# A change to a kernel

A Trainium2 kernel in raw Bass. Each change is traced through the code before it is run; then its result is given, and at the end why.

## The inputs

From the reference program:

~~~python
kernel_name = 'mk_audio_tower_d1_tok_audfeat1024_r4_4cb25a'
~~~

The reference program's inputs, by name, type and shape:

~~~text
x: float32 [32, 375, 256]
L0_tok_Wv: float32 [256, 256]
L0_tok_bv: float32 [256]
L0_tok_Wo: float32 [256, 256]
L0_tok_bo: float32 [256]
L0_tok_decay_w: float32 [32]
L0_attn_wq: float32 [256, 256]
L0_attn_bq: float32 [256]
L0_attn_wk: float32 [256, 256]
L0_attn_bk: float32 [256]
L0_attn_wv: float32 [256, 256]
L0_attn_bv: float32 [256]
L0_attn_wo: float32 [256, 256]
L0_attn_bo: float32 [256]
L0_ffn_router_w: float32 [256, 16]
L0_ffn_wg_r: float32 [16, 256, 64]
L0_ffn_wu_r: float32 [16, 256, 64]
L0_ffn_wd_r: float32 [16, 64, 256]
L0_ffn_wg_s: float32 [2, 256, 128]
L0_ffn_wu_s: float32 [2, 256, 128]
L0_ffn_wd_s: float32 [2, 128, 256]
~~~

## The kernel

This version passes the check below. Parts that the changes do not touch are left out, as marked.

~~~python
from contextlib import ExitStack
import concourse.bass as bass
from concourse import mybir
F32 = mybir.dt.float32
F32R = mybir.dt.float32r
BF16 = mybir.dt.bfloat16
I32 = mybir.dt.int32
U32 = mybir.dt.uint32
ALU = mybir.AluOpType
ACT = mybir.ActivationFunctionType
AX = mybir.AxisListType
P = 128
BANK = 512
# ... lines 14 to 19 left out
        self.S = self.S_in + 1
# ... lines 21 to 23 left out
        self.NT = -(-self.S // P)
        self.T = [min(P, self.S - P * t) for t in range(self.NT)]
# ... lines 26 to 34 left out
def wait_alone(eng, semaphore, value, passed):
    eng.wait_ge(semaphore, value)
    eng.sem_inc(passed, 1)
# ... lines 38 to 54 left out
def attention_phase(nc, sem, sh, front, experts, h2_dram, x_sorted, y_sorted, pages_cleared,
                    x, tok_Wv, tok_bv, tok_Wo, tok_bo, decay_w, wq, bq, wk, bk, wv, bv, wo, bo):
    S, D, NT, T, B = sh.S, sh.D, sh.NT, sh.T, sh.B
    BAND = P + sh.TAPS
    GROUPS, UNITS = 4, 7
# ... lines 60 to 63 left out
    with ExitStack() as ctx:
        def sb(name, shape, dt=F32):
            return ctx.enter_context(nc.sbuf_tensor(name, shape, dt))
        bank = [ctx.enter_context(nc.psum_tensor(f"bank{i}", [P, BANK], F32)) for i in range(8)]
        bank_max, bank_exp = bank[0:2], bank[2:4]
        bank_pv = bank[4:6]
        bank_dense = bank[6:8]
        ident = sb("ident", [P, P])
# ... lines 72 to 89 left out
        hid = [sb(f"hid{p}", [P, NT, D]) for p in range(2)]
        resid = [sb(f"resid{p}", [P, NT, D]) for p in range(2)]
        out_rows = [sb(f"out_rows{p}", [P, NT, D]) for p in range(2)]
        normed = sb("normed", [P, NT, D])
        stats = sb("stats", [P, NT, 6])
# ... lines 95 to 100 stand in the diff
        neg_max = sb("neg_max", [P, NT, 2, 8])
        maxT = [sb(f"maxT_{s}", [8, 2, S], F32R) for s in ("hi", "lo")]
        probs = [sb(f"probs{p}", [P, 4, PW]) for p in range(2)]
        attn_of = [sb(f"attn_of_{e}", [P, S]) for e in ("even", "odd")]
# ... lines 105 to 112 stand in the diff
        rows_loaded = [[sem(f"rows_loaded{p}_{h}") for h in range(2)] for p in range(2)]
        max_loaded = [[sem(f"max_loaded{p}_{h}") for h in range(2)] for p in range(2)]
        stored = [sem(f"stored{p}") for p in range(2)]
        dense_done = sem("dense_done")
        dense_hi = sem("dense_hi")
        dense_read = sem("dense_read")
        moments_done = sem("moments_done")
# ... lines 120 to 125 stand in the diff
        max_taken = sem("max_taken")
        exp_scores = sem("exp_scores")
        exp_done = sem("exp_done")
        probs_masked = sem("probs_masked")
        pv_done = sem("pv_done")
        even_kept = sem("even_kept")
        odd_kept = sem("odd_kept")
# ... lines 133 to 139 stand in the diff
               for i, n in enumerate(("wq", "wk", "wv", "tv", "to"))}
        perm = {n: flat1[:, 512 * i:512 * (i + 1)].rearrange("p (k d) -> p k d", k=2)
                for i, n in enumerate(("wq", "wk"))}
# ... lines 143 to 158 left out
        with nc.Block() as block:
# ... lines 160 to 176 left out
            def _(eng):
# ... lines 178 to 200 left out
            def _(eng):
                eng.memset(row, 0.0).then_inc(row_set, 1)
                eng.memset(ident[:, :], 0.0).then_inc(zeroed, 1)
# ... lines 204 to 216 left out
                                          compare_op=ALU.is_ge, fill=MASKED, base=64 * h,
                                          pattern=[[0, 4], [-1, P]], channel_multiplier=1).then_inc(idents, 1)
                eng.wait_ge(idents, 9)
# ... lines 220 to 225 stand in the diff
                    eng.memset(q_rows[p][:, :, :].bitcast(F32), 0.0)
            @block.tensor
            def _(eng):
# ... lines 229 to 251 left out
            def _(eng):
                chain = [0]
                def link(ins):
                    chain[0] += 1
                    ins.then_inc(v_chain, 1)
                    eng.wait_ge(v_chain, chain[0])
# ... lines 258 to 260 left out
                link(eng.memset(bvb, 1.0))
                for k in range(2):
                    link(eng.tensor_scalar(bvb[:, k, :], bvb[:, k, :], bv_col[:, k:k + 1], decay_sum,
                                           ALU.mult, ALU.mult))
                eng.wait_ge(toT_ps, 1)
# ... lines 266 to 271 stand in the diff
                for j in range(2):
                    link(eng.tensor_copy(w_mix[0][:, j, :], bank[2 + j][:, 0:D]))
                    link(eng.tensor_tensor(w_mix[1][:, j, :], bank[2 + j][:, 0:D], w_mix[0][:, j, :].bitcast(F32),
                                           ALU.subtract))
                link(eng.tensor_tensor(bias_mix[:, :], bank[4][:, 0:D], bo_b, ALU.add))
                eng.wait_ge(qkv_loaded, QKV_LOADS)
                for n, scale in (("wq", sh.HD ** -0.5), ("wk", 1.0)):
                    for e in range(2):
                        for h in range(2):
                            for k in range(2):
                                dst = perm[n][:, k, 128 * e + 64 * h:128 * e + 64 * h + 64]
                                src = raw[n][:, k, 128 * h:128 * h + 128].rearrange("p (j e f) -> p j e f", j=4, e=2)
# ... lines 284 to 286 left out
                            src = bias_row[n][:, 128 * h:128 * h + 128].rearrange("p (j e f) -> p j e f", j=4, e=2)
# ... lines 288 to 290 left out
                eng.sem_inc(bias_set, 1)
# ... lines 292 to 297 left out
                eng.wait_ge(toep_in, 16)
                eng.tensor_copy(band[:, :], toep[:, ::-1])
# ... lines 300 to 306 stand in the diff
                self.real = b + 2 * i if isinstance(i, int) else b
                self.mix = 0 <= self.real + 3 < B
                self.front = 0 <= self.real + 2 < B
                self.maxima = 0 <= self.real + 1 < B
                self.attend = 0 <= self.real < B
                self.finish = 0 <= self.real - 1 < B
                names = self.names(self.real)
                self.dense = {n: first_dense + k for k, n in enumerate(names)}
                self.after = first_dense + len(names)
            @staticmethod
# ... lines 317 to 324 stand in the diff
                n = self.b + stage_shift
                return (n // 2) * per + c + self.i * per
# ... lines 327 to 332 stand in the diff
        def run_steps(eng, step_fn):
            at = 0
# ... lines 335 to 344 left out
            for b in range(LOOP_FROM + 2, LAST - 2 * (LOOPS - 1) + 1):
                s = Step(b, LOOPS - 1, at)
                step_fn(s)
# ... lines 348 to 355 stand in the diff
                def open_bank(st, name):
                    par, k = st.product(name)
                    if st.dense[name] >= 2:
                        eng.wait_ge(dense_read, k - 1)
                    return bank_dense[par]
                def close(ins):
                    ins.then_inc(dense_done, 1)
                def split_product(out, pairs):
                    terms = [(a[i], m[j]) for a, m in pairs for i, j in ((0, 0), (0, 1), (1, 0))]
                    for n, (a, m) in enumerate(terms):
                        last = eng.matmul(out, a, m, start=(n == 0), stop=(n == len(terms) - 1),
                                          skip_group_check=True)
                    return last
                def split_rows(bank_, out, pairs, first):
                    terms = [(a[i], m[j]) for a, m in pairs for i, j in ((0, 0), (0, 1), (1, 0))]
                    for n, (a, m) in enumerate(terms):
                        last = eng.matmul(out, a, m, start=(first and n == 0), stop=(n == len(terms) - 1),
                                          skip_group_check=True)
                    return last
                def conv(st, j):
                    if j == 0:
                        eng.wait_ge(x_loaded[(st.b + 1) % 2], st.turn(3, 32, 32))
                    ps = open_bank(st, f"conv{j}")
                    xs = x_in[(st.b + 1) % 2]
                    for t in range(NT):
                        n = min(BAND, S - t * P)
                        kk = sh.T_in[t]
                        last = eng.matmul(ps[:, t * P:t * P + n], xs[0:kk, t, j * P:(j + 1) * P],
                                          band[0:kk, 0:n], start=(t == 0), stop=(t == NT - 1),
                                          skip_group_check=True)
                    close(last)
                def by_token(st, name, tiles, lhs, rhs):
                    ps = open_bank(st, name)
                    for n, t in enumerate(tiles):
                        tok = slice(t * P, t * P + T[t])
                        last = split_rows(ps, ps[0:T[t], n * D:(n + 1) * D],
                                          [([lhs[0][:, k, tok], lhs[1][:, k, tok]],
                                            [rhs[0][:, k, :], rhs[1][:, k, :]]) for k in range(2)], n == 0)
                    close(last)
                def hid_rows(st, n):
# ... lines 396 to 403 stand in the diff
                        last = eng.transpose(ps[:, t * P:t * P + T[t]], normed[0:T[t], t, j * P:(j + 1) * P],
                                             ident[0:T[t], 0:T[t]])
                    close(last)
                def query_key(st, name, j, w):
                    ps = open_bank(st, f"{name}{j}")
                    if name == "q" and j == 0:
                        par, k = st.product("nT1")
                        eng.wait_ge(dense_read, k + 1)
                    src = nT[st.b % 2]
                    close(split_product(ps[:, 0:S], [([w[0][:, k, j * P:(j + 1) * P], w[1][:, k, j * P:(j + 1) * P]],
                                                      [src[0][:, k, :], src[1][:, k, :]]) for k in range(2)]))
                def values(st, n):
# ... lines 416 to 423 stand in the diff
                                              w_o[:, k, :], start=(m == 0 and k == 0), stop=(k == 1),
                                              skip_group_check=True)
                    close(last)
                def max_T(st, half, shift):
                    ps = open_bank(st, f"maxT{half}")
                    eng.wait_ge(max_taken, st.at(shift, GROUPS * UNITS, 2 * UNITS * (half + 1)))
# ... lines 430 to 439 left out
                def scores_for_max(st, g, u, m):
                    ps = bank_max[(g * UNITS + u) % 2]
# ... lines 442 to 447 left out
                def hide_later_keys(g, u):
                    ps = bank_max[(g * UNITS + u) % 2]
# ... lines 450 to 452 left out
                    for h in range(2):
                        part, first = min(64, d - 64 * h), 64 * h
# ... lines 455 to 465 left out
                def scores_for_exp(st, g, u, m):
                    ps = bank_exp[(g * UNITS + u) % 2]
# ... lines 468 to 489 left out
                def products_with_values(st, g, shift, t):
                    par = (st.b + shift) % 2
                    e = 1 - g % 2
                    if g == 0 and t == 0:
# ... lines 494 to 501 stand in the diff
                                          val[par][0:kk, t, 4 * (g // 2) + j, 32 * e:32 * e + 32],
                                          probs[g % 2][0:kk, j, OFF[t]:OFF[t] + CUT[t]],
                                          start=(t == 0), stop=(t == NT - 1),
                                          tile_position=(0, 32 * j), skip_group_check=True)
                    if t == NT - 1:
                        last.then_inc(pv_done, 1)
                def step(st):
                    for n in range(GROUPS * UNITS):
# ... lines 510 to 514 left out
                        if u == 4:
                            for t in range(NT):
                                if g == 0 and st.finish:
                                    products_with_values(st, 3, -1, t)
                                if g > 0 and st.attend:
                                    products_with_values(st, g - 1, 0, t)
                        if n == 5 and st.attend:
# ... lines 522 to 531 stand in the diff
                            query_key(st, "k", 0, w_k)
# ... lines 533 to 546 stand in the diff
                def take_hi(st, name, dst, rows=P, bias=None):
                    par, k = st.product(name)
                    eng.wait_ge(dense_done, k + 1)
                    src = bank_dense[par][0:rows, 0:S]
                    if bias is None:
                        ins = eng.activation(dst, src, ACT.Copy)
# ... lines 553 to 558 stand in the diff
                        eng.wait_ge(joined, st.at(shift, 2, half))
                    eng.wait_ge(pv_done, st.at(shift, GROUPS, g + 1))
                    eng.activation(sum_of[e][:, :], bank_pv[e][:, 0:S], ACT.Copy, scale=strip_half[:, 1 - e:2 - e])
                    eng.activation(attn_of[e][:, :], bank_pv[e][:, 0:S], ACT.Copy, scale=strip_half[:, e:e + 1])\
                        .then_inc(odd_kept if e else even_kept, 1)
                def exps(st, g, u):
# ... lines 565 to 570 left out
                    first = heads[0]
# ... lines 572 to 580 left out
                def step(st):
                    for n in range(GROUPS * UNITS):
# ... lines 583 to 585 left out
                        if n == 2 and st.attend:
                            clear_pages(st)
                        if n == 5 and st.attend:
# ... lines 589 to 598 stand in the diff
                            for j in range(2):
                                take_hi(st, f"q{j}", q_flat[0][:, j, :], bias=bias_q[:, j:j + 1])
                        if n in (12, 19, 26) and st.attend:
                            keep(st, (12, 19, 26).index(n), 0)
# ... lines 603 to 605 left out
                        if n == 20 and st.maxima:
                            take_hi(st, "maxT0", maxT[0][0:8, 0, :], 8)
                        if st.mix and n == 24:
                            for j in range(2):
                                take_hi(st, f"conv{j}", mixed[0][:, j, :])
# ... lines 611 to 617 stand in the diff
                    eng.wait_ge(dense_hi, st.hi_at + [m for m in HI if m in st.dense].index(name) + 1)
                    src = bank_dense[par][0:rows, 0:S]
                    if bias is None:
                        ins = eng.tensor_tensor(dst, src, hi.bitcast(F32), ALU.subtract)
                    else:
                        ins = eng.scalar_tensor_tensor(out=dst, in0=src, scalar=bias, in1=hi.bitcast(F32),
                                                       op0=ALU.add, op1=ALU.subtract)
                    ins.then_inc(dense_read, 1)
                def maxima(st, g, u):
# ... lines 627 to 631 left out
                    src = bank_max[n % 2][0:T[t], 0:len(heads) * w].rearrange("q (m w) -> q m w", w=w)
                    first = 4 * e + heads[0]
                    dst = neg_max[0:T[t], t, hf, first:first + len(heads)]
                    eng.tensor_reduce(dst, src, AX.X, ALU.max, negate=True).then_inc(max_taken, 1)
                def hid_out(st, n):
# ... lines 637 to 639 left out
                    eng.wait_ge(dense_done, k + 1)
# ... lines 641 to 643 left out
                    last.then_inc(dense_read, 1)
                def norm_stats(st):
                    _, k = st.product("hid1")
                    eng.wait_ge(dense_read, k + 1)
                    for t in range(NT):
                        eng.bn_stats(stats[0:T[t], t, :], hid[st.b % 2][0:T[t], t, :]).then_inc(s_stats, 1)
# ... lines 650 to 661 stand in the diff
                    for m, t in enumerate([(0, 1), (2,)][n]):
                        dst = val[(st.b + 1) % 2][0:T[t], t, :, :].rearrange("k a (q f) -> k a q f", q=4)[:, :, 0::3, :]
                        src = bank_dense[par][0:T[t], m * D:(m + 1) * D].rearrange("k (a e f) -> k a e f", e=2, f=16)
                        b = bias_v[0:T[t], :].rearrange("k (a e f) -> k a e f", e=2, f=16)
                        last = eng.tensor_tensor(dst, src, b, ALU.add)
                    last.then_inc(dense_read, 1)
                def out_sum(st, n):
# ... lines 669 to 672 left out
                    par, k = st.product(f"out{n}")
                    eng.wait_ge(dense_done, k + 1)
                    for m, t in enumerate([(0, 1), (2,)][n]):
                        last = eng.tensor_tensor(out_rows[(st.b - 1) % 2][0:T[t], t, :],
# ... lines 677 to 723 stand in the diff
                            take_lo(st, f"conv{j}", mixed[1][:, j, :], mixed[0][:, j, :])
                hi_count = [0]
                FULL_HI = len(HI)
                def counted(st):
                    st.hi_at = hi_count[0] + st.i * (2 * FULL_HI)
                    step(st)
                    hi_count[0] += len([m for m in HI if m in st.dense])
                run_steps(eng, counted)
# ... lines 732 to 738 stand in the diff
                    eng.affine_select(out=blk, in_=blk, compare_op=ALU.is_ge, fill=0.0, base=0,
                                      pattern=[[0, 4], [1, d]], channel_multiplier=-1).then_inc(probs_masked, 1)
                def norm_scale(st):
# ... lines 742 to 766 stand in the diff
                    eng.wait_ge(dense_read, st.read_before("hid1"))
                    if st.finish:
                        _, k = st.product("out1")
                        eng.wait_ge(dense_read, k + 1)
                    for t in range(NT):
                        eng.tensor_tensor(resid[par][0:T[t], t, :], hid[par][0:T[t], t, :],
                                          bias_o[0:T[t], :], ALU.add).then_inc(resid_done, 1)
                def step(st):
                    if st.front:
# ... lines 776 to 793 stand in the diff
                def load_x(st):
                    for shift in (3, 4, 5) if st.b == FIRST else (5,):
                        if isinstance(st.i, int) and st.b + shift + 2 * st.i >= B:
                            continue
                        par = (st.b + shift) % 2
                        if shift == 5:
                            _, k = st.product("conv1")
                            wait_alone(eng, dense_done, k + 1, passed_sp)
# ... lines 802 to 807 left out
                def rows(st, half):
                    par = st.b % 2
                    if half == 0:
                        _, k = st.product("k1")
                        wait_alone(eng, dense_read, k + 1, passed_sp)
                    if st.attend:
                        eng.wait_ge(exp_done, st.at(0, GROUPS * UNITS, 2 * UNITS * (half + 1)))
                    for flat, dst, order in ((q_flat, q_rows, (0, 0, 1)), (k_flat, k_rows, (0, 1, 0))):
                        for c in range(2):
                            for n, part in enumerate(order):
                                eng.dma_start(dst[par][64 * c + 16 * n:64 * c + 16 * n + 16, 4 * half:4 * half + 4, :]
                                              .bitcast(F32),
                                              flat[part][64 * half:64 * half + 64, c, :].bitcast(F32)
                                              ).then_inc(rows_loaded[par][half], 16)
                    for c in range(2):
                        at, slots = 64 * c + ROWS, slice(4 * half, 4 * half + 4)
                        eng.dma_start(q_rows[par][at:at + 2, slots, :].bitcast(F32),
                                      q_rows[par][at + 2:at + 4, slots, :].bitcast(F32)
                                      ).then_inc(rows_loaded[par][half], 16)
                def max_rows(st, half, shift):
                    par = (st.b + shift) % 2
                    _, k = st.product(f"maxT{half}")
                    eng.wait_ge(dense_read, k + 1)
                    for c in range(2):
                        for part in range(2):
                            row_ = 64 * c + ROWS + part
                            eng.dma_start(q_rows[par][row_:row_ + 1, 4 * half:4 * half + 4, :].bitcast(F32),
                                          maxT[part][4 * c:4 * c + 4, half, :].bitcast(F32)).then_inc(max_loaded[par][half], 16)
                def load_experts(st):
                    for h in range(2):
                        eng.wait_ge(rows_loaded[st.b % 2][h], st.turn(0, 224, 224))
                    eng.wait_ge(dense_read, st.read_before("val1"))
                    experts.load(eng)
                def store(st):
# ... lines 842 to 844 left out
                    _, k = st.product("out1")
                    wait_alone(eng, dense_read, k + 1, passed_sp)
                    eng.dma_start(h2_dram[n, 0:full, :].rearrange("(t p) d -> p t d", p=P),
                                  out_rows[par][:, 0:NT - 1, :]).then_inc(stored[par], 16)
                    eng.dma_start(h2_dram[n, full:, :], out_rows[par][0:T[-1], NT - 1, :]).then_inc(stored[par], 16)
# ... lines 850 to 876 left out
    def at(self, shift, per=1, c=0):
        return (self.b + shift) * per + c + self.i * (self.unroll * per)
    def turn(self, shift, ring, per, c=0):
        return ((self.b + shift) // ring) * per + c + self.i * (self.unroll // ring * per)
def routing_phase(nc, sem, sh, experts, routed, h2_dram, x_sorted, base_dram, route_dram, page_dram):
    D, E, NS = sh.D, sh.E, sh.NS
    TOKENS = sh.B * sh.S
    TILES = 4
    PAGE = sh.PAGE
    GROUPS = -(-TOKENS // (TILES * P))
# ... lines 887 to 899 left out
    with ExitStack() as ctx:
        def sb(name, shape, dt=F32):
            return ctx.enter_context(nc.sbuf_tensor(name, shape, dt))
        bank = [ctx.enter_context(nc.psum_tensor(f"rbank{i}", [P, BANK], F32)) for i in range(8)]
# ... lines 904 to 907 left out
        ident = sb("r_ident", [P, P])
        earlier = sb("earlier", [P, P], BF16)
# ... lines 910 to 916 left out
        normed = [sb(f"r_normed{p}", [P, TILES, D]) for p in range(4)]
        nT = [sb(f"r_normedT{p}", [P, 2, TILES * P]) for p in range(2)]
        stats = sb("r_stats", [P, TILES, 6])
        moments = sb("r_moments", [P, TILES, 2])
        var_eps = sb("r_var_eps", [P, TILES])
        rstd = [sb(f"r_rstd{p}", [P, TILES]) for p in range(2)]
        scaled_mean = sb("scaled_mean", [P, TILES])
        shift_by = [sb(f"shift_by{p}", [P, TILES]) for p in range(2)]
# ... lines 925 to 959 left out
        passed_dve, passed_pool, passed_sp = (sem(f"r_passed_{e}") for e in ("dve", "pool", "sp"))
# ... lines 961 to 971 left out
        rstd_done = sem("r_rstd_done")
        scaled_done = sem("scaled_done")
        shift_done = sem("shift_done")
        normed_done = sem("r_normed_done")
# ... lines 976 to 1007 left out
        with nc.Block() as block:
            @block.tensor
            def _(eng):
                eng.wait_ge(r_consts, 1)
                eng.wait_ge(experts.loaded, experts.LOADS)
                def router(st):
                    src = nT[(st.b + 1) % 2]
# ... lines 1015 to 1022 left out
                def gate_up(st, c):
                    src = nT[st.b % 2]
# ... lines 1025 to 1037 left out
                def normed_T(st):
                    eng.wait_ge(normed_done, st.at(2, 1, 1))
                    for j in range(2):
                        if not st.before(2, 1):
                            eng.wait_ge(nT_done, st.at(2, 2, j - 1))
                        for t in range(tiles(st, 2)):
                            last = eng.transpose(bank_T[j][:, t * P:(t + 1) * P],
                                                 normed[(st.b + 2) % 4][:, t, j * P:(j + 1) * P], ident[:, :])
                        last.then_inc(T_done, 1)
# ... lines 1047 to 1056 left out
                def ranks(st):
# ... lines 1058 to 1063 left out
                    for u in range(n):
                        last = eng.matmul(ps_total, every[:, :], chosen[:, u, :], start=False, stop=(u == n - 1),
                                          skip_group_check=True)
# ... lines 1067 to 1083 left out
            def _(eng):
                routed.load(eng)
                def normalise(st):
                    par = (st.b + 2) % 2
                    eng.wait_ge(shift_done, st.at(2, 1, 1))
                    if not st.before(2, 4):
                        eng.wait_ge(scattered[(st.b + 2) % 4], st.turn(2, 4, 16 * 2 * TILES))
                    for t in range(tiles(st, 2)):
                        last = eng.activation(normed[(st.b + 2) % 4][:, t, :], h2[par][:, t, :], ACT.Identity,
                                              bias=shift_by[par][:, t:t + 1], scale=rstd[par][:, t:t + 1])
                    last.then_inc(normed_done, 1)
                def keep_logits(st):
# ... lines 1096 to 1099 left out
                    eng.activation(logits[:, 0:n, :], ps_logits[:, 0:n, :], ACT.Copy).then_inc(logits_kept, 1)
                def tanh_of(st, c):
# ... lines 1102 to 1105 left out
                    eng.activation(tanh[c][:, 0:n], bank_gate[c][:, 0:n], ACT.Tanh, scale=0.5).then_inc(tanh_done, 1)
                def keep_T(st, j):
                    n = tiles(st, 2) * P
                    eng.wait_ge(T_done, st.at(2, 2, j + 1))
                    eng.activation(nT[st.b % 2][:, j, 0:n], bank_T[j][:, 0:n], ACT.Copy).then_inc(nT_done, 1)
# ... lines 1111 to 1131 left out
            def _(eng):
                routed.clear(eng)
                eng.wait_ge(r_consts, 1)
                def stats_of(st):
                    par = (st.b + 3) % 2
                    if not st.before(3, 1):
                        wait_alone(eng, moments_done, st.at(3), passed_dve)
# ... lines 1139 to 1142 left out
                def moments_of(st):
                    if not st.before(3, 1):
                        eng.wait_ge(shift_done, st.at(3))
                    wait_alone(eng, stats_done, st.at(3, 1, 1), passed_dve)
# ... lines 1147 to 1149 left out
                def gated_of(st, c):
                    n = tiles(st, 0) * P
                    eng.wait_ge(tanh_done, st.at(0, 2, c + 1))
                    eng.scalar_tensor_tensor(out=gated[c][:, 0:n], in0=tanh[c][:, 0:n], scalar=1.0,
                                             in1=bank_gate[c][:, 0:n], op0=ALU.add, op1=ALU.mult).then_inc(gated_done, 1)
                def hidden_of(st, c):
# ... lines 1156 to 1160 left out
                    eng.scalar_tensor_tensor(out=hidden[c][:, 0:n], in0=gated[c][:, 0:n], scalar=0.5,
                                             in1=bank_up[:, 0:n], op0=ALU.mult, op1=ALU.mult).then_inc(hidden_done, 1)
# ... lines 1163 to 1173 left out
                def top_values(st):
                    wait_alone(eng, logits_kept, st.at(1, 1, 1), passed_dve)
# ... lines 1176 to 1178 left out
                def top_experts(st):
                    wait_alone(eng, top_step, st.at(1, TOP, 1), passed_dve)
# ... lines 1181 to 1469 left out
        self.down = [sb(f"w_down_{n}", [P, sh.E, sh.D]) for n in ("first", "second")]
# ... lines 1471 to 1486 left out
def pages_phase(nc, sem, sh, routed, x_sorted, y_sorted, base_dram, route_dram, page_dram, out_rows):
    D, E, MR = sh.D, sh.E, sh.MR
# ... lines 1489 to 1498 left out
    with ExitStack() as ctx:
        def sb(name, shape, dt=F32):
            return ctx.enter_context(nc.sbuf_tensor(name, shape, dt))
        bank = [ctx.enter_context(nc.psum_tensor(f"pbank{i}", [P, BANK], F32)) for i in range(8)]
        bank_T, bank_gu, bank_h, bank_y = bank[0:2], bank[2:4], bank[4], bank[5:7]
        ident = sb("p_ident", [P, P])
# ... lines 1505 to 1515 left out
        first = sb("first", [P, 2, D])
        result = [sb(f"result{p}", [P, 2 * D]) for p in range(2)]
        passed_pool, passed_sp = (sem(f"p_passed_{e}") for e in ("pool", "sp"))
# ... lines 1519 to 1767 left out
def audio_tower(nc, x, tok_Wv, tok_bv, tok_Wo, tok_bo, decay_w, wq, bq, wk, bk, wv, bv, wo, bo,
# ... lines 1769 to 1779 left out
    with ExitStack() as ctx:
        def sem(name):
            return ctx.enter_context(nc.semaphore(name))
        def sb(name, shape, dt=F32):
            return ctx.enter_context(nc.sbuf_tensor(name, shape, dt))
# ... lines 1785 to 1815 left out
~~~

## The check

Each version is built for the chip and then run in the instruction-level simulator with its race detector on. The run must end, and the outputs must be finite and agree with the reference within bounds. A version can fail by a data race, a semaphore race, a deadlock, NaN or inf, wrong values, a read of memory that it has not written, or a refusal by the build. The simulator fills memory that was never written with NaN and refuses most reads of bytes that still belong to an earlier tile.

## Change 1, to the kernel above

~~~diff
--- before.py
+++ after.py
@@ -95,6 +95,8 @@
         moments = sb("moments", [P, NT, 2])
         var_eps = sb("var_eps", [P, NT])
         rstd = sb("rstd", [P, NT])
+        scaled_mean = sb("row_scaled_mean", [P, NT])
+        shift_by = sb("row_shift_by", [P, NT])
         q_rows = [sb(f"q_rows{p}", [P, 8, S], F32R) for p in range(2)]
         k_rows = [sb(f"k_rows{p}", [P, 8, S], F32R) for p in range(2)]
         val = [sb(f"val{p}", [P, NT, 8, 64]) for p in range(2)]
@@ -105,8 +107,9 @@
         sum_of = [sb(f"sum_of_{e}", [P, S]) for e in ("even", "odd")]
         attn_raw = sb("attn_raw", [P, S])
         sums_swapped = sb("sums_swapped", [P, S])
-        sums = sb("sums", [P, S])
-        recip = sb("recip", [P, S])
+        pick = sb("pick", [P, 4, 2])
+        recip = sb("recip", [P, NT, 8])
+        recip_wide = sb("recip_wide", [P, NT, P])
         attnT = sb("attnT", [P, 2, S])
         passed_dve, passed_pool, passed_sp = (sem(f"passed_{e}") for e in ("dve", "pool", "sp"))
         x_loaded = [sem(f"x_loaded{p}") for p in range(2)]
@@ -120,6 +123,8 @@
         s_stats = sem("s_stats")
         var_done = sem("var_done")
         rstd_done = sem("rstd_done")
+        scaled_done = sem("row_scaled_done")
+        shift_done = sem("row_shift_done")
         normed_done = sem("normed_done")
         resid_done = sem("resid_done")
         max_scores = sem("max_scores")
@@ -133,7 +138,7 @@
         joined = sem("joined")
         sums_ready = sem("sums_ready")
         recip_done = sem("recip_done")
-        attn_done = sem("attn_done")
+        recip_spread = sem("recip_spread")
         flat0 = probs[0][:, :, :].rearrange("p a b -> p (a b)")
         flat1 = probs[1][:, :, :].rearrange("p a b -> p (a b)")
         raw = {n: flat0[:, 512 * i:512 * (i + 1)].rearrange("p (k d) -> p k d", k=2)
@@ -220,6 +225,7 @@
                 eng.memset(minus_half[:, :], -0.5)
                 eng.memset(zeros[:, :], 0.0)
                 eng.memset(moments[:, :, :], 1.0)
+                eng.memset(recip[:, :, :], 1.0)
                 for p in range(2):
                     eng.memset(val[p][:, :, :, :], 1.0)
                     eng.memset(k_rows[p][:, :, :].bitcast(F32), 1.0)
@@ -266,6 +272,7 @@
                 eng.tensor_copy(toT[:, 0, :], bank[0][:, 0:D])
                 link(eng.tensor_copy(toT[:, 1, :], bank[1][:, 0:D]))
                 eng.sem_inc(toT_sb, 1)
+                link(eng.tensor_copy(pick[:, :, :], ident[:, :].rearrange("p (j e f) -> p j e f", j=4, e=2)[:, :, ::-1, 0]))
                 link(eng.tensor_reduce(strip_half[:, :], ident[:, :].rearrange("p (j e f) -> p e j f", j=4, e=2),
                                        AX.XY, ALU.add))
                 eng.wait_ge(mix_ps, 1)
@@ -300,7 +307,7 @@
                 eng.wait_ge(late_loaded, LATE_LOADS)
         FIRST, LAST = -3, B
         LOOP_FROM, LOOPS = 1, (B - 6) // 2
-        DENSE = 16
+        DENSE = 18
         class Step:
             def __init__(self, b, i, first_dense):
                 self.b, self.i, self.first = b, i, first_dense
@@ -317,8 +324,10 @@
             def names(b):
                 mix, front, maxima, attend, finish = (0 <= b + d < B for d in (3, 2, 1, 0, -1))
                 return (["hid0", "hid1"] * front + ["maxT1"] * attend + ["val0"] * maxima
-                        + ["nT0", "nT1", "q0", "q1", "k0", "k1"] * front + ["maxT0"] * maxima
-                        + ["out0", "out1"] * finish + ["conv0", "conv1"] * mix + ["val1"] * maxima)
+                        + ["sumT1"] * (finish and not front) + ["nT0", "nT1"] * front + ["recB1"] * finish
+                        + ["q0", "q1", "k0", "k1"] * front + ["maxT0"] * maxima
+                        + ["sumT0"] * (attend and not finish) + ["out0", "out1"] * finish
+                        + ["conv0", "conv1"] * mix + ["val1"] * maxima + ["recB0"] * attend)
             def at(self, stage_shift, per, c):
                 return (self.b + stage_shift) * per + c + self.i * (2 * per)
             def turn(self, stage_shift, per=1, c=0):
@@ -327,6 +336,14 @@
             def product(self, name):
                 k = self.dense[name]
                 return k % 2, k + self.i * (2 * DENSE)
+            def sums_with(self, half):
+                if half:
+                    return "nT0" if self.front else "sumT1"
+                return "out1" if self.finish else "sumT0"
+            def product_before(self, name):
+                k = self.read_before(name) - 1
+                names = self.names(self.real - 1)
+                return (self.first - len(names) + names.index(name)) % 2, k
             def read_before(self, name):
                 names = self.names(self.real - 1)
                 return self.first - len(names) + names.index(name) + 1 + self.i * (2 * DENSE)
@@ -348,8 +365,10 @@
                 at = s.after
         assert LOOP_FROM + 2 * LOOPS + 2 < B
         MAX_UNITS = [(0, (0, 1, 2, 3)), (1, (0, 1)), (1, (2, 3)), (2, (0,)), (2, (1,)), (2, (2,)), (2, (3,))]
-        EXP_UNITS = [(2, (0, 1, 2, 3)), (1, (0, 1)), (1, (2, 3)), (0, (0,)), (0, (1,)), (0, (2,)), (0, (3,))]
+        EXP_UNITS = [(0, (0,)), (0, (1,)), (0, (2,)), (0, (3,)), (1, (0, 1)), (1, (2, 3)), (2, (0, 1, 2, 3))]
         KEYS_OF = [P, 2 * P, S]
+        SUMS_AT = BANK - 8 * NT
+        assert SUMS_AT >= S
         with nc.Block() as block:
             @block.tensor
             def _(eng):
@@ -396,8 +415,29 @@
                     if n == 0:
                         eng.wait_ge(dense_read, st.read_before("conv1"))
                     by_token(st, f"hid{n}", [(0, 1), (2,)][n], mixed, w_mix)
+                def sums_T(ps, st, half, shift):
+                    eng.wait_ge(sums_ready, st.at(shift, 2, half + 1))
+                    for t in range(NT):
+                        last = eng.matmul(ps[0:T[t], SUMS_AT + 8 * t:SUMS_AT + 8 * t + 8],
+                                          sums_swapped[:, t * P:t * P + T[t]],
+                                          pick[:, :, :].rearrange("p j e -> p (j e)"),
+                                          start=(t == 0), stop=True, skip_group_check=True)
+                    return last
+                def sums_T_alone(st, half, shift):
+                    name = f"sumT{half}"
+                    if name in st.dense:
+                        close(sums_T(open_bank(st, name), st, half, shift))
+                def recip_rows(st, half, shift):
+                    ps = open_bank(st, f"recB{half}")
+                    eng.wait_ge(recip_spread, st.at(shift, 2, half + 1))
+                    for t in range(NT):
+                        last = eng.matmul(ps[:, t * P:t * P + T[t]], recip_wide[0:T[t], t, :],
+                                          ident[0:T[t], 0:T[t]], start=(t == 0), stop=True, skip_group_check=True)
+                    close(last)
                 def normed_T(st, j):
                     ps = open_bank(st, f"nT{j}")
+                    if j == 0 and st.finish:
+                        sums_T(ps, st, 1, -1)
                     if j == 0:
                         eng.wait_ge(normed_done, st.at(2, NT, NT))
                     for t in range(NT):
@@ -416,8 +456,11 @@
                     by_token(st, f"val{n}", [(0, 1), (2,)][n], nT[(st.b + 1) % 2], w_v)
                 def out_rows_(st, n):
                     if n == 0:
-                        eng.wait_ge(attn_done, st.at(-1, 2, 2))
+                        _, k = st.product("recB1")
+                        eng.wait_ge(dense_read, k + 1)
                     ps = open_bank(st, f"out{n}")
+                    if n == 1 and st.attend:
+                        sums_T(ps, st, 0, 0)
                     for m, t in enumerate([(0, 1), (2,)][n]):
                         for k in range(2):
                             last = eng.matmul(ps[0:T[t], m * D:(m + 1) * D], attnT[:, k, t * P:t * P + T[t]],
@@ -494,8 +537,7 @@
                         eng.wait_ge(dense_read, st.read_before("val1"))
                     if t == 0 and not (st.b == 0 and isinstance(st.i, int) and g < 2):
                         eng.wait_ge(odd_kept if e else even_kept, st.at(shift, 2, g // 2))
-                    if t == 0:
-                        eng.wait_ge(probs_masked, st.at(shift, GROUPS * NT, g * NT + NT))
+                    eng.wait_ge(probs_masked, st.at(shift, GROUPS * NT, g * NT + t + 1))
                     kk = T[t]
                     for j in range(4):
                         last = eng.matmul(bank_pv[e][32 * j:32 * j + 32, t * P:S],
@@ -522,10 +564,15 @@
                             max_T(st, 1, 0)
                         if n == 5 and st.maxima:
                             values(st, 0)
-                        if n == 8 and st.front:
-                            normed_T(st, 0)
-                            normed_T(st, 1)
-                        if n == 13 and st.front:
+                        if n == 8:
+                            if st.finish:
+                                sums_T_alone(st, 1, -1)
+                            if st.front:
+                                normed_T(st, 0)
+                                normed_T(st, 1)
+                        if n == 12 and st.finish:
+                            recip_rows(st, 1, -1)
+                        if n == 14 and st.front:
                             query_key(st, "q", 0, w_q)
                             query_key(st, "q", 1, w_q)
                         if n == 17 and st.front:
@@ -533,14 +580,19 @@
                             query_key(st, "k", 1, w_k)
                         if n == 20 and st.maxima:
                             max_T(st, 0, 1)
-                        if n == 22 and st.finish:
-                            out_rows_(st, 0)
-                            out_rows_(st, 1)
+                        if n == 22:
+                            if st.attend:
+                                sums_T_alone(st, 0, 0)
+                            if st.finish:
+                                out_rows_(st, 0)
+                                out_rows_(st, 1)
                         if n == 24 and st.mix:
                             conv(st, 0)
                             conv(st, 1)
                         if n == 27 and st.maxima:
                             values(st, 1)
+                        if n == 27 and st.attend:
+                            recip_rows(st, 0, 0)
                 run_steps(eng, step)
             @block.scalar
             def _(eng):
@@ -553,6 +605,17 @@
                     else:
                         ins = eng.activation(dst, src, ACT.Identity, bias=bias)
                     ins.then_inc(dense_hi, 1)
+                def normalise(st):
+                    eng.wait_ge(shift_done, st.at(2, 1, 1))
+                    for t in range(NT):
+                        eng.activation(normed[0:T[t], t, :], hid[st.b % 2][0:T[t], t, :], ACT.Identity,
+                                       bias=shift_by[0:T[t], t:t + 1], scale=rstd[0:T[t], t:t + 1])\
+                            .then_inc(normed_done, 1)
+                def spread(st, half, shift):
+                    eng.wait_ge(recip_done, st.at(shift, 2, half + 1))
+                    eng.activation(recip_wide[:, :, :].rearrange("q t (h a) -> q (t h) a", h=8),
+                                   recip[:, :, :].rearrange("q t (h a) -> q (t h) a", a=1).broadcast_to([P, NT * 8, 16]),
+                                   ACT.Copy).then_inc(recip_spread, 1)
                 def keep(st, g, shift):
                     half, e = g // 2, 1 - g % 2
                     if not (isinstance(st.i, int) and st.b + shift == 0 and half == 0):
@@ -589,10 +652,16 @@
                             take_hi(st, "maxT1", maxT[0][0:8, 1, :], 8)
                         if n == 5 and st.finish:
                             keep(st, 3, -1)
+                        if n == 6 and st.front:
+                            normalise(st)
                         if st.front and n == 8:
                             for j in range(2):
                                 take_hi(st, f"nT{j}", nT[st.b % 2][0][:, j, :])
-                        if st.front and n == 13:
+                        if n == 10 and st.finish:
+                            spread(st, 1, -1)
+                        if n == 25 and st.attend:
+                            spread(st, 0, 0)
+                        if st.front and n == 14:
                             if not (isinstance(st.i, int) and st.b == -2):
                                 for h in range(2):
                                     eng.wait_ge(rows_loaded[(st.b + 1) % 2][h], st.turn(1, 224, 224))
@@ -611,7 +680,6 @@
                 run_steps(eng, step)
             @block.vector
             def _(eng):
-                HALF_1_AT, HALF_0_AT = (10, 11, 12, 13, 16), (22, 24, 25, 26, 27)
                 HI = ["maxT1", "nT0", "nT1", "q0", "q1", "k0", "k1", "maxT0", "conv0", "conv1"]
                 def take_lo(st, name, dst, hi, rows=P, bias=None):
                     par, k = st.product(name)
@@ -650,12 +718,6 @@
                     for t in range(NT):
                         wait_alone(eng, s_stats, st.at(2, NT, t + 1), passed_dve)
                         eng.bn_aggr(moments[0:T[t], t, :], stats[0:T[t], t, :]).then_inc(moments_done, 1)
-                def norm(st):
-                    eng.wait_ge(rstd_done, st.at(2, 1, 1))
-                    for t in range(NT):
-                        eng.tensor_scalar(normed[0:T[t], t, :], hid[st.b % 2][0:T[t], t, :],
-                                          moments[0:T[t], t, 0:1], rstd[0:T[t], t:t + 1],
-                                          ALU.subtract, ALU.mult).then_inc(normed_done, 1)
                 def values(st, n):
                     par, k = st.product(f"val{n}")
                     eng.wait_ge(dense_done, k + 1)
@@ -677,47 +739,66 @@
                                           bank_dense[par][0:T[t], m * D:(m + 1) * D],
                                           resid[(st.b - 1) % 2][0:T[t], t, :], ALU.add)
                     last.then_inc(dense_read, 1)
-                def gather_sums(st, half, shift, piece):
-                    if piece == 0:
-                        wait_alone(eng, joined, st.at(shift, 2, half + 1), passed_dve)
-                        eng.stream_shuffle(sums[:, :], sums_swapped[:, :], [(i + 16) % 32 for i in range(32)])\
-                            .then_inc(sums_ready, 1)
-                    else:
-                        if piece == 1:
-                            eng.wait_ge(sums_ready, st.at(shift, 2, half + 1))
-                        cols = slice((piece - 1) * (S // 4), piece * (S // 4))
-                        eng.reciprocal(recip[:, cols], sums[:, cols]).then_inc(recip_done, 1)
+                def reciprocals(st, half, shift):
+                    par, k = st.product(st.sums_with(half))
+                    eng.wait_ge(dense_done, k + 1)
+                    src = bank_dense[par]
+                    eng.reciprocal(recip[:, 0:2, :], src[:, SUMS_AT:SUMS_AT + 16].rearrange("q (t h) -> q t h", t=2))
+                    ins = eng.reciprocal(recip[0:T[2], 2, :], src[0:T[2], SUMS_AT + 16:SUMS_AT + 24])
+                    ins.then_inc(recip_done, 1)
+                def reciprocals_alone(st, half, shift):
+                    if f"sumT{half}" in st.dense:
+                        reciprocals(st, half, shift)
+                        wait_alone(eng, recip_done, st.at(shift, 2, half + 1), passed_dve)
+                        eng.sem_inc(dense_read, 1)
+                def normalised(st, half, shift):
+                    par, k = st.product("recB1") if half else st.product_before("recB0")
+                    eng.wait_ge(dense_done, k + 1)
+                    eng.wait_ge(joined, st.at(shift, 2, half + 1))
+                    if 0 <= st.real - 2:
+                        eng.wait_ge(dense_read, st.read_before("out1"))
+                    eng.tensor_tensor(attnT[:, half, :], attn_raw[:, :], bank_dense[par][:, 0:S], ALU.mult)\
+                        .then_inc(dense_read, 1)
                 def step(st):
                     for n in range(GROUPS * UNITS):
                         g, u = divmod(n, UNITS)
                         if st.maxima:
                             maxima(st, g, u)
+                        if n == 0 and st.finish:
+                            normalised(st, 0, -1)
                         if st.front and n in (2, 3):
                             hid_out(st, n - 2)
                             if n == 3:
                                 norm_stats(st)
-                        if n == 5 and st.front:
-                            norm(st)
                         if n == 6 and st.attend:
                             take_lo(st, "maxT1", maxT[1][0:8, 1, :], maxT[0][0:8, 1, :], 8)
-                        if st.finish and n in HALF_1_AT:
-                            gather_sums(st, 1, -1, HALF_1_AT.index(n))
                         if st.maxima and n in (7, 27):
                             values(st, (7, 27).index(n))
+                        if n == 9 and st.finish:
+                            reciprocals_alone(st, 1, -1)
                         if st.front and n in (9, 10):
                             j = n - 9
+                            if j == 0 and st.finish:
+                                _, k = st.product("nT0")
+                                wait_alone(eng, dense_hi, st.hi_at + [m for m in HI if m in st.dense].index("nT0") + 1,
+                                           passed_dve)
+                                reciprocals(st, 1, -1)
                             take_lo(st, f"nT{j}", nT[st.b % 2][1][:, j, :], nT[st.b % 2][0][:, j, :])
-                        if st.front and n in (14, 15):
-                            j = n - 14
+                        if n == 13 and st.finish:
+                            normalised(st, 1, -1)
+                        if st.front and n in (15, 16):
+                            j = n - 15
                             take_lo(st, f"q{j}", q_flat[1][:, j, :], q_flat[0][:, j, :], bias=bias_q[:, j:j + 1])
                         if st.front and n in (18, 19):
                             j = n - 18
                             take_lo(st, f"k{j}", k_flat[1][:, j, :], k_flat[0][:, j, :], bias=bias_k[:, j:j + 1])
                         if n == 21 and st.maxima:
                             take_lo(st, "maxT0", maxT[1][0:8, 0, :], maxT[0][0:8, 0, :], 8)
-                        if st.attend and n in HALF_0_AT:
-                            gather_sums(st, 0, 0, HALF_0_AT.index(n))
+                        if n == 23 and st.attend:
+                            reciprocals_alone(st, 0, 0)
                         if st.finish and n in (23, 24):
+                            if n == 24 and st.attend:
+                                reciprocals(st, 0, 0)
                             out_sum(st, n - 23)
                         if st.mix and n in (25, 26):
                             j = n - 25
@@ -732,7 +813,7 @@
             @block.gpsimd
             def _(eng):
                 def mask(st, g, t):
-                    last_unit = (7, 3, 1)[t]
+                    last_unit = (4, 6, 7)[t]
                     wait_alone(eng, exp_done, st.at(0, GROUPS * UNITS, g * UNITS + last_unit), passed_pool)
                     d = T[t]
                     blk = probs[g % 2][0:d, :, OFF[t]:OFF[t] + d]
@@ -742,25 +823,24 @@
                     wait_alone(eng, moments_done, st.at(2, NT, NT), passed_pool)
                     eng.tensor_scalar(var_eps[:, :], moments[:, :, 1], EPS, None, ALU.add).then_inc(var_done, 1)
                     eng.wait_ge(var_done, st.at(2, 1, 1))
+                    if not (isinstance(st.i, int) and st.b == -2):
+                        wait_alone(eng, normed_done, st.at(2, NT, 0), passed_pool)
                     eng.tensor_tensor(rstd[:, :], var_eps[:, :], minus_half[:, :], ALU.pow).then_inc(rstd_done, 1)
-                def normalise(st, half, shift):
-                    if shift == 0:
-                        if st.finish:
-                            _, k = st.product("out1")
-                            eng.wait_ge(dense_read, k + 1)
-                    elif 0 <= st.real - 2:
-                        eng.wait_ge(dense_read, st.read_before("out1"))
-                    eng.wait_ge(joined, st.at(shift, 2, half + 1))
-                    eng.wait_ge(recip_done, st.at(shift, 8, 4 * half + 4))
-                    eng.tensor_tensor(attnT[:, half, :], attn_raw[:, :], recip[:, :], ALU.mult).then_inc(attn_done, 1)
+                    eng.wait_ge(rstd_done, st.at(2, 1, 1))
+                    eng.tensor_tensor(scaled_mean[:, :], moments[:, :, 0], rstd[:, :], ALU.mult).then_inc(scaled_done, 1)
+                    wait_alone(eng, scaled_done, st.at(2, 1, 1), passed_pool)
+                    eng.tensor_scalar(shift_by[:, :], scaled_mean[:, :], -1.0, None, ALU.mult).then_inc(shift_done, 1)
                 def join(st, half, shift):
-                    if not (isinstance(st.i, int) and st.b + shift == 0 and half == 0):
-                        eng.wait_ge(sums_ready, st.at(shift, 2, half))
-                        eng.wait_ge(attn_done, st.at(shift, 2, half))
+                    if half:
+                        eng.wait_ge(dense_read, st.read_before("recB0"))
+                    elif st.finish:
+                        _, k = st.product("recB1")
+                        eng.wait_ge(dense_read, k + 1)
                     eng.wait_ge(even_kept, st.at(shift, 2, half + 1))
                     eng.wait_ge(odd_kept, st.at(shift, 2, half + 1))
-                    eng.tensor_tensor(attn_raw[:, :], attn_of[0][:, :], attn_of[1][:, :], ALU.add)
                     eng.tensor_tensor(sums_swapped[:, :], sum_of[0][:, :], sum_of[1][:, :], ALU.add)\
+                        .then_inc(sums_ready, 1)
+                    eng.tensor_tensor(attn_raw[:, :], attn_of[0][:, :], attn_of[1][:, :], ALU.add)\
                         .then_inc(joined, 1)
                 def residual(st):
                     par = (st.b + 1) % 2
@@ -776,18 +856,14 @@
                         norm_scale(st)
                     for g in range(GROUPS):
                         if st.attend:
-                            for t in reversed(range(NT)):
+                            for t in range(NT):
                                 mask(st, g, t)
                         if g == 0 and st.finish:
                             join(st, 1, -1)
-                        if g == 1 and st.finish:
-                            normalise(st, 1, -1)
                         if g == 2 and st.attend:
                             join(st, 0, 0)
                         if g == 2 and st.maxima:
                             residual(st)
-                    if st.attend:
-                        normalise(st, 0, 0)
                 run_steps(eng, step)
             @block.sync
             def _(eng):
~~~

### Trace

1. The diff in order.
 - New SBUF: `row_scaled_mean`, `row_shift_by`, `pick` [128,4,2], `recip` [128,NT,8], `recip_wide` [128,NT,128]; `sums` and the [P,S] `recip` go.
 - Semaphores: `scaled_done`, `shift_done`, `recip_spread` added; `attn_done` removed.
 - `recip` memset to 1.0; `pick` built from `ident`; `DENSE` 16 to 18.
 - `names` gains sumT1, recB1, sumT0, recB0; `EXP_UNITS` reversed; `SUMS_AT`.
 - Tensor: `sums_T`, `recip_rows`, per-t wait on `probs_masked`. Scalar: `normalise`, `spread`. Vector: `reciprocals`, `normalised`. Pool: mask order, `norm_scale` chain, `join`.

2. Sizes. NT=3 follows from `[(0, 1), (2,)]`, and S is between 257 and 384. `SUMS_AT` = 512-24 = 488. The sums use columns 488..511, inside the 2 KiB bank. nT0 writes columns 0..S-1 and out1 writes 0..255, so all are disjoint. Removed: 2·S·4 bytes. Added: `recip_wide` 1536 bytes, plus 96+32+24. With S above 256 the removed bytes exceed 2048, so SBUF shrinks.

3. Dense count in a steady step: hid 2, maxT1, val0, nT 2, recB1, q/k 4, maxT0, out 2, conv 2, val1, recB0 = 18. It matches `DENSE`. It is even, so the parity k%2 holds over two-step loops. sumT1 needs finish and not front, and sumT0 needs attend and not finish; neither occurs in a full step.

4. Tensor order against `names`: hid0, hid1, maxT1, val0 (n=5), n=8 sumT1/nT, n=12 recB1, n=14 q, n=17 k, n=20 maxT0, n=22 sumT0/out, n=24 conv, n=27 val1, recB0. It matches. Vector increments of `dense_read` must follow the same order: hid (2,3), maxT1 (6), val0 (7), sumT1 or nT (9,10), recB1 (13), q (15,16), k (18,19), maxT0 (21), sumT0 (23), out (23,24), conv (25,26), val1 (27), recB0 at the next step's n=0, after its `maxima` and before hid at 2. It matches. For the last attend step b=B-1, the next step b=B has finish, and `product_before` names come from `self.real - 1`.

5. Waits that assume recB0 is read within its own step? hid0 needs `read_before("conv1")`, and `open_bank` waits k-1. `close` of recB0 at n=27 is the last tensor entry, opened after conv1 has been read; Vector reads conv1 at 26 and val1 at 27. Next step hid0 opens with k-1 reads, up to val1; hid1 waits for the recB0 read, which is at n=0 on Vector. `st.dense[name] >= 2` holds in steady steps. No cycle appears here.

6. `read_before("hid1")` in `residual`, and `load_experts` with `read_before("val1")`, use names of the previous step and indices computed from the list. They remain valid. `products_with_values` with `read_before("val1")` likewise.

7. Bank reuse by the sums. sums_T writes into nT0's bank before nT0 proper. Its first matmul has start=True at t==0; the later t have start False and clear bits, so they overwrite. In partitions T[t] of t=0, all 128 rows: every quadrant is cleared. Then nT0's `eng.transpose` overwrites in its own columns. An fp32 transpose may act as a starting matmul and clear bits, yet the data in 488.. stays. The Trainium skill's PSUM page says only bits are cleared, not data. Out1: its matmul has start=(m==0 and k==0), t=2, with T[2] rows. It clears bits there and leaves the sums.

8. Operand check of `sums_T`: `sums_swapped[:, t*P:...]` stationary is K=128 by T[t]; `pick` moving is 128×8; out is [T[t],8]. All fp32. `pick` = `ident` viewed p (j e f), reversed e, f=0: column (j,e') picks partition 32j+16(1-e'). Sums are swapped: the sum of head (j,e) sits in the other 16-row half, as the removed shuffle by (i+16)%32 shows. So `recip` column h=2j+e holds head (j,e)'s sum. `recip_wide` broadcasts 16 per h, so column 16h+a, which is partition 32j+16e+a. The matmul with lhsT `recip_wide[0:T[t], t, :]` and identity gives out[c,q]=wide[q,c]. Correct. Is every one of the 16 rows a sum? Val is memset to 1 in the other columns, so f=0 serves.

9. `pick` build: ident is waited earlier, as `strip_half` reads ident on the next line through the same engine, where `toT_ps` implies the transposes ran. The slice `[:, :, ::-1, 0]` gives [P,4,2], equal to `pick`. Tensor's read of `pick`: `link` is followed by later `bias_set` and a chain of Vector products; sums_T waits `sums_ready`, which follows Pool `join`, after scalar `keep`, which reads `strip_half`, itself linked after `pick`. Ordered.

10. `recip` rows beyond T[2] at t=2: Pool memsets 1.0 and `spread` reads all partitions. Vector's `recip[:, 0:2, :]` reads PSUM partitions 0..127, written by t=0,1 at 128 rows. Memset order: Pool's memset stands with the other memsets such as `moments`, read under the same gates. The Vector writes only rows 0..T[2].

11. `reciprocals` increments. The first `reciprocal` carries no increment while `recip_done` is on the second. Same-queue ops on Vector complete in order, as strict FIFO. In the steady case `take_lo` nT0 follows and increments `dense_read`; `out_sum(1)` likewise. The `reciprocals_alone` path does `wait_alone(recip_done)` then sem_inc of `dense_read`.
 WAR: `recip` for half 0 rewritten at Vector 24 after half 1's `spread` at scalar n=10. Vector waited at 13 for dense_done of recB1, which needs `recip_spread`. Closed. Half 1 rewritten at n=9: `normalised(0,-1)` at n=0 waited for recB0. Closed.

12. `recip_wide` WAR: `spread` half h waits `recip_done`, whose Vector queue comes after `normalised` of the other half, which waited for recB done. Closed. `sums_swapped` WAR: `join` half 1 waits `read_before("recB0")`; that read followed the reciprocals, which followed the sums matmul. `join` half 0 waits on the recB1 read. In b=0, no finish and half 0 is first. `attn_raw` is read by `normalised`, which increments `dense_read`: covered. `sum_of` reuse by `keep`: its lines, partly in the diff, wait `joined` at (shift,2,half), and `joined` is now on the later Pool add; `sums_swapped` add is before it in Pool order. Per-core overlap does not matter, because each core finishes its own share of the first before the second.

13. `attnT` half 1, step b: written by `normalised(1,-1)` after `read_before("out1")`; half 0 at n=0 for batch b-1 likewise, when real≥2. At real=1 that wait is left out: on the loop's first trip nothing has read it before, and on later trips the `dense_done` wait for recB0, which the tensor issues after out1, covers the read. `out_rows_` waits the recB1 read, and since Vector reads are in order, recB0's is covered.

14. Deadlock trial. Vector n=0 `normalised(0,-1)` needs recB0 from the tensor's n=27 of step b-1, which needs `recip_spread` at scalar n=25, needing `recip_done` from Vector n=24, needing dense_done of out1 at tensor n=22, whose sums need `sums_ready` from Pool `join(0)` in g=2, needing `keep(1,0)` at scalar n=19. Pool join follows masks of g=2, needing exps to unit 21. Scalar `exps` of g=3 uses probs[1], freed by pv of g=1 at tensor n=18. No back edge. Half 1: `keep` 3 at scalar n=5, pv at tensor n=4, join in Pool g=0 after masks of g 0, needing exps of units 1..7, that is scalar n=6. Scalar n=6 `normalise` waits `shift_done`, from Pool `norm_scale`, placed before the g loop. The tensor at n=8 waits `sums_ready` before nT0; scores already issued to n≈7 plus this step's own units feed exp units 0..6. Closed.

15. `norm_scale`: `rstd` and `shift_by` overwritten after `wait_alone(normed_done, st.at(2,NT,0))`. `scaled_mean` is written after rstd_done and its reader finished earlier in Pool. `moments` WAR: Vector's `bn_aggr` overwrites `moments` that Pool's `scaled_mean` reads. The next step's `norm_stats` comes after Vector `take_lo` nT0 waits `dense_hi`, hence `normed_done`, `shift_done`. Closed. `hid` is read now by Scalar; `hid_out` rewrites it two steps later, after nT. Closed.

16. EXP_UNITS: t=0 done after 4 units, t=1 after 6, t=2 after 7; mask uses (4,6,7). Matches. `products_with_values` now writes t=0 first with `start=(t == 0)` over columns 0..S, then t*P:S; previously the same. The per-t wait counts g·NT+t+1 match ascending masks. `neg_max` and the `q_rows` max rows are loaded by half, before n with g; an unseen wait in `exps` does not depend on t from the printed lines, and the bodies of `exps` are left out.

17. PSUM collisions: Vector `reciprocals` reads nT0's bank after dense_done, while Scalar `take_hi` reads the same bank. `wait_alone(dense_hi, … "nT0")+1` orders them. For out1, sumT0 and sumT1 no scalar read exists. In the next-bank case, nT1 uses the other bank. `normalised` reads recB, which has no scalar reader. Closed.

18. Weighed: the riskiest new access is the sums columns sharing nT0's bank, closed by the `wait_alone(eng, dense_hi, ...)` line and by data surviving a bit clear. The forecast is a pass, with remaining doubt on the left-out `exps` lines.

Verdict before the run: it passes the check (chance of passing: 77 in 100).

### Result

The version passed the check. It also gave the right result on a Trainium2 chip.

## Why change 1 passed

A near version failed with a data race:

~~~text
PsumBankConflict: PSUM bank conflict (core 0): DVE READ(bank7) and the earlier PE WRITE(bank7) both use PSUM bank 7, partitions 0-31, and nothing orders them: the earlier instruction is PE instruction #549 and engine DVE is only synchronized with PE instructions through #532.
Prior Instruction I-960 :  PE Matmult out=[dt.float32@bank7_set+256:[[512, 128], [1, 256]]] in=[dt.float32r@w_mix_hi_set+256:[[512, 128], [1, 256]], dt.float32r@mixed_lo_set+504:[[752, 128], [1, 128]]] start_tensor_calc=False stop_tensor_calc=True tile_size=(128, 128) tile_position=(0, 0)  update:S[dense_done]++1
[cut]
~~~

From that version to this one:

~~~diff
--- before.py
+++ after.py
@@ -328,5 +328,5 @@
                         + ["q0", "q1", "k0", "k1"] * front + ["maxT0"] * maxima
                         + ["sumT0"] * (attend and not finish) + ["out0", "out1"] * finish
-                        + ["conv0", "conv1"] * mix + ["recB0"] * attend + ["val1"] * maxima)
+                        + ["conv0", "conv1"] * mix + ["val1"] * maxima + ["recB0"] * attend)
             def at(self, stage_shift, per, c):
                 return (self.b + stage_shift) * per + c + self.i * (2 * per)
@@ -590,8 +590,8 @@
                             conv(st, 0)
                             conv(st, 1)
+                        if n == 27 and st.maxima:
+                            values(st, 1)
                         if n == 27 and st.attend:
                             recip_rows(st, 0, 0)
-                        if n == 27 and st.maxima:
-                            values(st, 1)
                 run_steps(eng, step)
             @block.scalar
~~~

The `dense_read` semaphore counts reads without naming them, so the products in `names`, the tensor issues and the Vector reads must share one order. Vector reads val1 at n=27 and recB0 only at the next step's n=0, in `normalised(0, -1)`.

The passing code has `["val1"] * maxima + ["recB0"] * attend` and issues `values(st, 1)` before `recip_rows(st, 0, 0)`. In a full step val1 is product 16 and recB0 is 17. The next hid0 is product 18 and takes val1's bank. Its `eng.wait_ge(dense_read, k - 1)` needs 17 reads, ending with val1's. hid1 takes recB0's bank and needs 18 reads, so it waits for recB0's.

The near version had both orders swapped, so recB0 was product 16 and shared hid0's bank. Vector's val1 read was still the 17th increment. It met hid0's wait while recB0 was unread.

The message fits. The PE write to bank7 at +256 reads `w_mix_hi` and `mixed_lo` and increments `dense_done`, which is the last matmul of hid0. The DVE read is likely that of `normalised`; the message does not name it. The deciding rule, counts met in read order, comes from the code. The PSUM skill page makes a same-bank, same-quadrant overlap a hardware error.

The trace in hindsight. The forecast was right. Steps 4 and 5 decided it: step 4 matched the Vector reads to `names`, and step 5 found that hid0 waits for reads "up to val1" and hid1 for the recB0 read. Recounted: 18 products in a full step, with waits of 17 and 18 reads. Step 18 ranked the sums columns in nT0's bank as the riskiest access, while the near version broke at recB0's place in the order.

Step 16 rested partly on the left-out body of `exps`, step 10 on gates it did not name and step 9 on inference about `ident`. The pass settles those doubts for the simulator, and the chip gave the right result too.

To carry over. When a product is added to a bank rotation guarded by one counting semaphore, check that its place in the producer's order equals its place in the reader's order, across the step boundary too. Then count which read meets the wait of the next product in its bank.
